# A change to a kernel

A Trainium2 kernel in raw Bass. Each change is traced through the code before it is run; then its result is given, and at the end why.

## The kernel

This version passes the check below. Parts that the changes do not touch are left out, as marked.

~~~python
from contextlib import ExitStack
import numpy as np
import concourse.bass as bass
from concourse import mybir
F32 = mybir.dt.float32
BF16 = mybir.dt.bfloat16
I32 = mybir.dt.int32
AX_X = mybir.AxisListType.X
ALU = mybir.AluOpType
ACT = mybir.ActivationFunctionType
P = 128
H = 128
# ... lines 13 to 15 left out
NT = -(-N // P)
NP = NT * P
N_ET = -(-E // P)
STEPS = N_ET + NT - 1
SC = -(-STEPS // P)
# ... lines 21 to 23 left out
SLOT = 264
# ... lines 25 to 32 left out
REGS = 8
# ... lines 34 to 51 left out
STAGES = {
    "l0": ("turn", "copy", "first", "relu", "second", "residual", *LN1, "affine", *LN2, *NORM2, "table"),
    "l1a": (*NORM0, "scale", "turn", "copy", "first", "bias", *NORM1, "relu", "hturn", *NORM2, "table", "hcopy",
            "second", "residual"),
    "l1b": (*NORM0, "scale", "load", "turn", "copy", "first", "bias", *NORM1, "residual", *LN1, "xturn", "xcopy",
            "parts", "table"),
    "l2": ("present", "turn", "copy", "first", "relu", "second", "residual", *LN1, "xturn", "xcopy", "parts", "table"),
    "l3": ("residual", *LN1, "store"),
}
LAYERS = tuple(STAGES)
PIECES = ("hi", "rest", "mid", "lo")
REGULAR = {
    "l0": ("turn", "copy", "first", "relu", "second", "residual", *LN1, "affine", *LN2, *NORM2, "table", *PIECES),
    "l1a": ("xturn", "xcopy", *NORM0, "scale", "turn", "copy", "first", "bias", *NORM1, "relu", "hturn", *NORM2, "table",
            "hi", "hcopy", "rest", "second", "mid", "residual", "lo"),
    "l1b": STAGES["l1b"],
    "l2": STAGES["l2"],
    "l3": STAGES["l3"],
}
DENSE = ("l0", "l1a", "l1b")
POS = 7
HALF = 4 * POS
REC_STEP, REC = 4, 64
WIN_EDGES = REC - REC_STEP + 1
PAIRS = NP // 4
# ... lines 77 to 86 stand in the diff
    def up(self):
        self.n += 1
        return 1
class Kit:
    pass
def gtiles(g):
    return range(START[g], START[g + 1])
def gslice(g):
    return slice(START[g], START[g + 1])
def wide(ap, c):
    return ap.rearrange("p (t c) -> p t c", c=c)
def spread(bias, n, c):
    return bias[:, 0:c].unsqueeze(1).to_broadcast([P, n, c])
def before_group(g):
    return g - 2 if g == NG - 1 else g - 1
def banks_of(g):
    return {NG - 2: (4, 5), NG - 1: (6, 7)}.get(g, (4, 5, 6, 7))
def low(g):
    return banks_of(g)[:len(banks_of(g)) // 2]
def high(g):
    return banks_of(g)[len(banks_of(g)) // 2:]
def region(buf, g, width, half=0):
    words = GMAX * H2 // (2 if g >= NG - 2 else 1)
    at0 = (words if g == NG - 1 else 0) + half * words // 2
# ... lines 111 to 138 left out
    due, tail, at = {}, [], 0
# ... lines 140 to 163 left out
class Plan:
    def __init__(self, k, layer, regular):
# ... lines 166 to 168 left out
        self.before = LAYERS[:LAYERS.index(layer)]
# ... lines 170 to 175 left out
        self.freed = k.sem("l0_freed") if layer == "l0" else self.summed
    def sem(self, stage):
        return self.k.sem(f"stage_{stage}")
# ... lines 179 to 193 left out
OUTPUTS = {"l0": ("l1a",), "l1a": ("l1b", "h1wr1"), "l1b": ("l2",), "l2": ("l3",)}
DENSE_OUTPUTS = {"l0": (), "l1a": ("h1wr1",), "l1b": ("l2", "nodes")}
# ... lines 196 to 200 left out
def place(s, banks, cols):
    return banks[s // PAIR % len(banks)][:, s % PAIR * H2:s % PAIR * H2 + cols]
def tensor_step(k, p, s, cols, n_banks, newest_ready):
    T = k.nc.tensor
# ... lines 205 to 217 left out
def vector_one_hots(k, p, s, locs):
    V, n = k.nc.vector, min(OH_BATCH, STEPS - s)
    if s + n > OH_RING:
        V.wait_ge(p.product, s + n - OH_RING)
    V.tensor_tensor(k.OH[:, s % OH_RING:s % OH_RING + n, :], k.IOTA.unsqueeze(1).to_broadcast([P, n, P]),
                    locs[:, s:s + n].unsqueeze(2).to_broadcast([P, n, P]), ALU.is_equal).then_inc(p.hot, 1)
def vector_add(k, p, s, cols, n_banks):
    V = k.nc.vector
# ... lines 226 to 231 left out
    dst = k.ACC[:, bass.ds(V.snap(k.ve_regs[s % REGS], min_val=0, max_val=(NT - 1) * SLOT), cols)]
    V.tensor_tensor(dst, dst, place(s, k.bank[:n_banks], cols), ALU.add).then_inc(p.added, 1)
# ... lines 234 to 248 left out
def gather(k, p, i, table, width, at=0):
# ... lines 250 to 252 left out
def turn(k, g, src, width, banks, sem):
    n = 0
    for j in gtiles(g):
        for b in range(width // P):
            t = k.nc.tensor.transpose(k.bank[banks[n // 4]][:, n % 4 * P:(n % 4 + 1) * P],
# ... lines 258 to 260 left out
def copy_out(k, g, dst, width, banks, sem):
    for b, lo in enumerate(range(0, GROUPS[g] * width, 512)):
        m = min(512, GROUPS[g] * width - lo)
        t = k.nc.scalar.copy(region(dst, g, width)[:, lo:lo + m], k.bank[banks[b]][:, 0:m])
    t.then_inc(sem, 1)
def copy_aux(k, g, banks, sem, dst=None):
    dst = k.AUX3[:, gslice(g), :] if dst is None else dst
    for b, q, n in parts(g, 4):
        t = k.nc.scalar.copy(dst[:, q:q + n, :], wide(k.bank[banks[b]][:, 0:n * P], P))
    t.then_inc(sem, 1)
def products(k, g, left, right, width, banks, sem):
    per = 512 // width
    for q in range(GROUPS[g]):
        for i, block in enumerate(left(q)):
            t = k.nc.tensor.matmul(k.bank[banks[q // per]][:, q % per * width:(q % per + 1) * width], block, right[i],
                                   start=i == 0, stop=i == len(right) - 1)
    t.then_inc(sem, 1)
def relu_bias(k, g, bias, sem):
    for b, q, n in parts(g, 4):
        t = k.nc.scalar.activation(region(k.HT, g, P)[:, q * P:(q + n) * P], k.bank[high(g)[b]][:, 0:n * P], ACT.Relu,
# ... lines 281 to 283 left out
    V, at0 = k.nc.vector, GMAX // 2 if g == NG - 1 else 0
# ... lines 285 to 293 left out
def vector_invert(k, p, g, stage):
    V = k.nc.vector
    V.reciprocal(k.RSTD[:, gslice(g)], k.RSTD[:, gslice(g)]).then_inc(k.order.sem, k.order.up())
    V.wait_ge(k.order.sem, k.order.n)
    V.scalar_tensor_tensor(k.NMR[:, gslice(g)], k.MV[:, gslice(g), 0], -1.0, k.RSTD[:, gslice(g)], ALU.mult,
                           ALU.mult).then_inc(p.sem(stage), 1)
def scalar_normalise(k, p, g, src, dst, stage):
    for j in gtiles(g):
        t = k.nc.scalar.activation(dst(j), src(j), ACT.Identity, bias=k.NMR[:, j:j + 1], scale=k.RSTD[:, j:j + 1])
    t.then_inc(p.sem(stage), 1)
def scalar_squares(k, p, g, which, src, width, stage):
    A, n = k.nc.scalar, k.junk
# ... lines 306 to 323 left out
def vector_h_norm(k, conv, g):
    V, o = k.nc.vector, k.order
    V.tensor_tensor(k.HN[:, conv, gslice(g)], k.SS[:, 2, gslice(g)], k.RN[:, 2, gslice(g)],
                    ALU.mult).then_inc(o.sem, o.up())
    V.wait_ge(o.sem, o.n)
    V.tensor_scalar(k.HN[:, conv, gslice(g)], k.HN[:, conv, gslice(g)], k.scal[:, 1 + conv:2 + conv], None,
                    ALU.mult).then_inc(o.sem, o.up())
def vector_scale(k, p, g, rows, conv, stage):
    V, o = k.nc.vector, k.order
    V.tensor_tensor(k.RN[:, 0, gslice(g)], k.RN[:, 0, gslice(g)], k.HN[:, conv, gslice(g)],
                    ALU.mult).then_inc(o.sem, o.up())
    V.wait_ge(o.sem, o.n)
    for j in gtiles(g):
        t = V.tensor_scalar(rows(j), rows(j), k.RN[:, 0, j:j + 1], None, ALU.mult)
    t.then_inc(p.sem(stage), 1)
def vector_normed_rows(k, p, g, src, dst, stage):
    for j in gtiles(g):
        t = k.nc.vector.tensor_scalar(dst(j), src(j), k.RN[:, 2, j:j + 1], None, ALU.mult)
    t.then_inc(p.sem(stage), 1)
def store(k, p, what, g, dst, src):
    if g >= 2:
        k.nc.sync.wait_ge(*p.stored(what, g - 2))
    k.nc.sync.dma_start(dst, src).then_inc(p.stored(what, g)[0], 16)
def tensor_l0(k, p):
    T = k.nc.tensor
    def node(stage, g):
# ... lines 350 to 354 left out
        elif stage == "first":
            T.wait_ge(*p.at("copy", g))
            for b, q, n in parts(g, 4):
                t = T.matmul(k.bank[high(g)[b]][:, 0:n * P], k.w1t0[:], region(k.ZT, g, P)[:, q * P:(q + n) * P],
# ... lines 359 to 372 left out
def vector_l0(k, p):
    V, o = k.nc.vector, k.order
    def node(stage, g):
        if stage == "residual":
            V.wait_ge(*p.at("second", g))
            V.wait_ge(k.sem("l0_aux_set"), NG)
            for b, q, n in parts(g, 4):
                v = k.AUX3[:, START[g] + q:START[g] + q + n, :]
                t = V.tensor_tensor(v, wide(k.bank[low(g)[b]][:, 0:n * H], H), v, ALU.add)
# ... lines 382 to 388 left out
        elif stage == "affine":
            v = k.AUX3[:, gslice(g), :]
            V.wait_ge(*p.at("normalise", g))
            V.tensor_tensor(v, v, spread(k.gam, GROUPS[g], H), ALU.mult).then_inc(o.sem, o.up())
# ... lines 393 to 429 left out
def scalar_l0(k, p):
    A = k.nc.scalar
    def node(stage, g):
        if stage == "copy":
# ... lines 434 to 464 left out
def gpsimd_l0(k, p):
    gpsimd_gathers(k, p, k.tab["l0"], H, 0)
# ... lines 467 to 470 left out
def tensor_l1a(k, p):
    T = k.nc.tensor
    def node(stage, g):
# ... lines 474 to 476 left out
        elif stage == "first":
            T.wait_ge(*p.at("copy", g))
# ... lines 479 to 497 left out
def vector_l1a(k, p):
    V = k.nc.vector
    def node(stage, g):
# ... lines 501 to 509 left out
        elif stage == "bias":
            V.wait_ge(*p.at("first", g))
            for b, q, n in parts(g, 2):
                j = START[g] + q
                t = V.tensor_tensor(k.ACC3[:, j:j + n, 0:H2], wide(k.bank[banks_of(g)[b]][:, 0:n * H2], H2),
# ... lines 515 to 533 left out
        elif stage == "residual":
# ... lines 535 to 537 left out
            for b, q, n in parts(g, 4):
                t = V.tensor_tensor(wide(region(k.HT, g, H)[:, q * H:(q + n) * H], H),
                                    wide(k.bank[low(g)[b]][:, 0:n * H], H), spread(k.bl1, n, H), ALU.add)
# ... lines 541 to 549 left out
def scalar_l1a(k, p):
    A = k.nc.scalar
    def node(stage, g):
# ... lines 553 to 560 left out
        elif stage == "copy":
# ... lines 562 to 593 left out
def sync_l1a(k, p):
    S = k.nc.sync
    for stage, g in [p.due[s] for s in sorted(p.due)] + p.tail:
# ... lines 597 to 599 left out
        elif stage == "residual":
            S.wait_ge(*p.at("residual", g))
            store(k, p, "h1wr1", g, table_rows(k.aux1, g), wide(region(k.HT, g, H), H))
def tensor_l1b(k, p):
    T = k.nc.tensor
    def node(stage, g):
# ... lines 606 to 608 left out
        elif stage == "first":
            T.wait_ge(*p.at("copy", g))
            products(k, g, lambda q: blocks(k.ZT, g, q, 2), [k.wl1[:, 0, :], k.wl1[:, 1, :]], H, low(g), p.sem(stage))
        elif stage == "xturn":
            T.wait_ge(*p.at("normalise", g))
            turn(k, g, k.xt, H, high(g), p.sem(stage))
# ... lines 615 to 624 left out
def vector_l1b(k, p):
    V = k.nc.vector
    def node(stage, g):
# ... lines 628 to 636 left out
        elif stage == "bias":
            V.wait_ge(*p.at("first", g))
            V.wait_ge(k.sem(f"load_h1wr1_{g % 2}"), 16 * (g // 2 + 1))
            for b, q, n in parts(g, 4):
                rows = k.rows3(g)[:, q:q + n, :]
                t = V.tensor_tensor(rows, wide(k.bank[low(g)[b]][:, 0:n * H], H), rows, ALU.add)
# ... lines 643 to 649 left out
        elif stage == "residual":
            V.wait_ge(*p.at("inverse1", g))
            for j in gtiles(g):
                t = V.scalar_tensor_tensor(k.row3(j), k.row3(j), k.RN[:, 1, j:j + 1], k.xt(j), ALU.mult, ALU.add)
# ... lines 654 to 660 left out
        elif stage == "table":
# ... lines 662 to 664 left out
            for b, q, n in parts(g, 2):
                j = START[g] + q
                both = wide(k.bank[banks_of(g)[b]][:, 0:n * H2], H2)
# ... lines 668 to 678 left out
def scalar_l1b(k, p):
    A = k.nc.scalar
    def node(stage, g):
# ... lines 682 to 689 left out
        elif stage == "copy":
# ... lines 691 to 704 left out
        elif stage == "xcopy":
            A.wait_ge(*p.at("xturn", g))
            copy_aux(k, g, high(g), p.sem(stage))
# ... lines 708 to 725 left out
def tensor_l2(k, p):
    T = k.nc.tensor
    def node(stage, g):
# ... lines 729 to 731 left out
        elif stage == "first":
            T.wait_ge(*p.at("copy", g))
            for b, q, n in parts(g, 4):
                o = k.bank[high(g)[b]][:, 0:n * P]
# ... lines 736 to 741 left out
        elif stage == "xturn":
            T.wait_ge(*p.at("normalise", g))
            turn(k, g, k.xt, H, high(g), p.sem(stage))
# ... lines 745 to 781 left out
def vector_l2(k, p):
    V, o = k.nc.vector, k.order
    def node(stage, g):
        if stage == "present":
# ... lines 786 to 788 left out
            for j in gtiles(g):
                t = V.tensor_scalar(k.ACC3[:, j, 0:H], k.ACC3[:, j, 0:H], k.ACC3[:, j, H:H + 1], None, ALU.mult)
            t.then_inc(p.sem(stage), 1)
        elif stage == "residual":
            V.wait_ge(*p.at("second", g))
            for b, q, n in parts(g, 4):
                V.tensor_tensor(k.ACC3[:, START[g] + q:START[g] + q + n, 0:H], wide(k.bank[low(g)[b]][:, 0:n * H], H),
# ... lines 796 to 805 left out
        elif stage == "table":
# ... lines 807 to 809 left out
            rows = wide(region(k.HT, g, H2), H2)
            for b, q, n in parts(g, 2):
                t = V.tensor_tensor(rows[:, q:q + n, :], wide(k.bank[banks_of(g)[b]][:, 0:n * H2], H2),
# ... lines 813 to 819 left out
    def message(i):
        if i < N_ET:
            V.wait_ge(*p.landed(i))
            rows = k.RG3[:, i % RING, UP:UP + H]
            V.scalar_tensor_tensor(rows, k.ww[:], k.WEIGHT[:, i:i + 1], rows, ALU.mult,
# ... lines 825 to 854 left out
def scalar_l2(k, p):
    A = k.nc.scalar
    def node(stage, g):
        if stage == "copy":
# ... lines 859 to 871 left out
        elif stage == "xcopy":
            A.wait_ge(*p.at("xturn", g))
            copy_aux(k, g, high(g), p.sem(stage))
# ... lines 875 to 879 left out
    for c in range(NCH):
# ... lines 881 to 887 left out
        A.copy(k.RG3[:, slot:slot + n, 0:H], wide(k.bank[BACK][:, 0:n * P], P)).then_inc(k.sem("l2_back_copied"), 1)
# ... lines 889 to 900 left out
def sync_l2(k, p):
# ... lines 902 to 906 left out
    def table(g):
        S.wait_ge(*p.at("table", g))
        store(k, p, "l3", g, table_rows(k.tab["l3"], g, 2), wide(region(k.HT, g, H2), H2))
    def load_mask(c):
        if c >= 2:
            S.wait_ge(k.sem("l2_scanned"), c - 1)
        S.dma_start(k.MASK[:, c % 2, :], k.mask_dram[0:1, c * 512:(c + 1) * 512].to_broadcast([P, 512])).then_inc(
# ... lines 914 to 929 left out
    T = k.nc.tensor
# ... lines 931 to 936 left out
def vector_l3(k, p):
    V = k.nc.vector
# ... lines 939 to 951 left out
    for g in range(NG):
        V.wait_ge(k.sem("l3_self"), g + 1)
        for b, q, n in parts(g, 4):
            j = START[g] + q
            t = V.tensor_tensor(k.ACC3[:, j:j + n, 0:H], wide(k.bank[k.pairs[g % 2][b]][:, 0:n * H], H),
# ... lines 957 to 968 left out
    A = k.nc.scalar
# ... lines 970 to 994 left out
LAYER_PROGRAMS = {
    "l0": (tensor_l0, vector_l0, scalar_l0, gpsimd_l0, sync_l0),
# ... lines 997 to 1001 left out
WINDOW_CHUNKS = ((0, 16), (16, SETS))
PIECE_CHUNKS = [(t, min(t + 4, NT)) for t in range(0, NT, 4)]
def tensor_windows(k):
    T = k.nc.tensor
    for c in range(SC):
        T.wait_ge(k.sem("win_compared"), c + 1)
        for s in range(SETS):
# ... lines 1009 to 1011 left out
    for cc in range(0, SETS // 2, 4):
        last = min(cc + 4, SETS // 2)
        T.wait_ge(k.sem("win_keyed"), 1 if 2 * last <= WINDOW_CHUNKS[0][1] else 2)
        if cc:
            T.wait_ge(k.sem("win_copied"), cc // 4)
        for pairs in range(cc, last):
            at = slice((pairs - cc) * P, (pairs - cc + 1) * P)
            T.matmul(k.bank[6][:, at], k.KW[:, 2 * pairs:2 * pairs + 2, :].rearrange("p h e -> p (h e)"), k.IDB,
                     start=True, stop=True)
            t = T.matmul(k.bank[7][:, at], k.SW[:, 2 * pairs:2 * pairs + 2, :].rearrange("p h e -> p (h e)"), k.IDB,
                         start=True, stop=True)
        t.then_inc(k.sem("win_turned"), 1)
def vector_windows(k):
    V, o = k.nc.vector, k.order
    def settled():
        V.wait_ge(o.sem, o.n)
    V.tensor_copy(k.FIRSTW[:], k.DROWS[:, :, 0]).then_inc(o.sem, o.up())
    V.tensor_copy(k.IDB, k.IDENT)
    V.memset(k.ones_b[:], 1.0)
    V.wait_ge(k.load_windows.sem, k.load_windows.n)
    settled()
    for c in range(SC):
# ... lines 1034 to 1040 stand in the diff
    V.tensor_scalar(k.WTK[:], k.WTK[:], -1.0, 0.0, ALU.add, ALU.max).then_inc(o.sem, o.up())
    settled()
    V.tensor_copy(k.WTKI[:], k.WTK[:]).then_inc(k.sem("win_boundary"), 1)
    for n, (a, b) in enumerate(WINDOW_CHUNKS):
        less = k.LTW[:, 0:(b - a) * P].rearrange("p (s e) -> p s e", e=P)
        V.wait_ge(k.sem(f"win_rows_{n}"), 16 * (b - a))
        V.tensor_tensor(less, k.BRW[:, a:b, :], k.THR[:, a:b].unsqueeze(2).to_broadcast([P, b - a, P]),
                        ALU.is_lt).then_inc(o.sem, o.up())
        settled()
        V.tensor_reduce(k.WCNT[:, a:b], less, AX_X, ALU.add).then_inc(o.sem, o.up())
        settled()
        V.scalar_tensor_tensor(k.WCNT[:, a:b], k.WTK[:, a:b], float(P), k.WCNT[:, a:b], ALU.mult,
                               ALU.add).then_inc(o.sem, o.up())
        settled()
        V.tensor_copy(k.WSTI[:, a:b], k.WCNT[:, a:b]).then_inc(o.sem, o.up())
        settled()
        V.tensor_scalar(k.WSTI[:, a:b], k.WSTI[:, a:b], 2, None, ALU.logical_shift_right).then_inc(k.sem("win_starts"), 1)
# ... lines 1058 to 1071 stand in the diff
                               ALU.add).then_inc(k.sem("win_keyed"), 1)
        if n + 1 < len(WINDOW_CHUNKS):
            V.wait_ge(k.sem("win_keyed"), n + 1)
def scalar_windows(k):
    A = k.nc.scalar
    def middle(i):
        a, b = PIECE_CHUNKS[i]
        A.wait_ge(k.sem("x_rest"), i + 1)
        A.copy(k.XP0[:, a:b, 1, :], k.R1[i % 4][:, 0:b - a, :]).then_inc(k.sem("x_mid"), 1)
    for i, (a, b) in enumerate(PIECE_CHUNKS):
        A.copy(k.XP0[:, a:b, 0, :], k.X[:, a:b, :]).then_inc(k.sem("x_hi"), 1)
        if i:
# ... lines 1084 to 1090 stand in the diff
def gpsimd_windows(k):
    G = k.nc.gpsimd
    def rest(i):
        a, b = PIECE_CHUNKS[i]
        G.wait_ge(k.sem("x_hi"), i + 1)
        if i >= 4:
            G.wait_ge(k.sem("x_lo"), i - 3)
        G.tensor_tensor(k.R1[i % 4][:, 0:b - a, :], k.X[:, a:b, :], k.XP0[:, a:b, 0, :],
                        ALU.subtract).then_inc(k.sem("x_rest"), 1)
    def lowest(i):
        a, b = PIECE_CHUNKS[i]
        G.wait_ge(k.sem("x_mid"), i + 1)
        G.tensor_tensor(k.XP0[:, a:b, 2, :], k.R1[i % 4][:, 0:b - a, :], k.XP0[:, a:b, 1, :],
                        ALU.subtract).then_inc(k.sem("x_lo"), 1)
    def gathers(name, dst, table, index, a, b):
        for s in range(a, b):
            G.indirect_dma_start(dst[:, s, :], None, table,
                                 bass.IndirectOffsetOnAxis(ap=index[:, s:s + 1], axis=0)).then_inc(k.sem(name), 16)
    half = len(PIECE_CHUNKS) // 2
    for i in range(half):
# ... lines 1111 to 1119 left out
    for i in range(half, len(PIECE_CHUNKS)):
# ... lines 1121 to 1123 left out
HALVES = {"l0": 1, "l1a": 1, "l1b": 2}
N_SUMS = {"l0": 2, "l1a": 4, "l1b": 2}
# ... lines 1126 to 1128 left out
def slab(k, layer, j):
    return k.slabs[layer][j % len(k.slabs[layer])]
# ... lines 1131 to 1140 left out
def tensor_sums(k, p, j, q, moving):
    T, n = k.nc.tensor, N_SUMS[p.layer]
    if q == 0 and p.layer == "l0":
        T.wait_ge(k.sem("l0_slab"), j + 1)
    if q in (0, HALF // POS) and p.layer != "l0":
# ... lines 1146 to 1148 left out
    for s in range(POS * q, POS * q + POS):
        for m, b in enumerate(sums_banks(p, j)):
            t = T.matmul(k.bank[b][:, 0:3 * H].rearrange("p (k c) -> p k c", c=H), slab(k, p.layer, j)[:, s, :],
                         moving(s, m), start=s == 0, stop=s == NT - 1)
    if q in (HALF // POS - 1, POS - 1):
        t.then_inc(p.product, 1)
def sums_of(k, p, j):
    b = sums_banks(p, j)
    return k.PS[:, b[0]:b[-1] + 1, 0:3 * H].rearrange("p b (k c) -> p b c k", c=H)
def load_slab(k, layer, j, h):
    if j < NT:
        a, b = ((0, HALF), (HALF, NT))[h]
        k.nc.sync.dma_start(slab(k, layer, j)[:, a:b, :].rearrange("p s d -> p (s d)"),
                            k.counts_dram[j][:, a * P:b * P]).then_inc(slab_landed(k, layer, j, h)[0], 16)
def row_pieces_hi(k, p, g, dst, src, stage):
    k.nc.scalar.copy(dst, src).then_inc(p.sem(stage), 1)
def row_pieces_rest(k, p, g, dst, src, piece, stage):
    k.nc.vector.tensor_tensor(dst, src, piece, ALU.subtract).then_inc(p.sem(stage), 1)
def tensor_counts(k, j, u):
    T, unit, half = k.nc.tensor, UNITS * j + u, 2 * j + u // 4
    T.wait_ge(k.sem("l0_onehot"), half + 1)
# ... lines 1170 to 1181 stand in the diff
    def node(stage, g):
        if stage == "turn":
            T.wait_ge(p.summed, START[g + 1])
            if before_group(g) >= 0:
                T.wait_ge(*p.at("residual", before_group(g)))
            turn(k, g, gbuf_row(k, 0, H), H, low(g), p.sem(stage))
        elif stage == "first":
            T.wait_ge(*p.at("copy", g))
            for b, q, n in parts(g, 4):
                t = T.matmul(k.bank[high(g)[b]][:, 0:n * P], k.w1t0[:], region(k.ZT, g, P)[:, q * P:(q + n) * P],
                             start=True, stop=True)
            t.then_inc(p.sem(stage), 1)
        elif stage == "second":
            T.wait_ge(*p.at("relu", g))
            products(k, g, lambda q: blocks(k.HT, g, q), [k.w2t0[:]], H, low(g), p.sem(stage))
    tensor_windows(k)
    T.wait_ge(k.load_weights.sem, k.load_weights.n)
    for u in range(UNITS):
        tensor_counts(k, 0, u)
    T.wait_ge(k.sem("x_lo"), len(PIECE_CHUNKS))
    for n in range(POS * NT):
        j, q = divmod(n, POS)
        if j + 1 < NT:
            for u in UNITS_AT[q]:
                tensor_counts(k, j + 1, u)
        tensor_sums(k, p, j, q, lambda s, m: k.XP0[:, s, :, :])
        for stage, g in p.due.get(n, ()):
            node(stage, g)
    for stage, g in p.tail:
        node(stage, g)
def dense_vector_l0(k, p):
    V, o = k.nc.vector, k.order
# ... lines 1214 to 1225 stand in the diff
        g, row = group_of(j), gbuf_row(k, 0, H)(j)
        V.wait_ge(p.product, 2 * j + 2)
        if j == START[g] and g >= 2:
            V.wait_ge(*p.at("lo", g - 2))
        V.tensor_reduce(row, sums_of(k, p, j)[:, 0], AX_X, ALU.add).then_inc(p.freed, 1)
        V.wait_ge(p.freed, j + 1)
        V.scalar_tensor_tensor(row, k.X[:, j, :], k.scal[:, 0:1], row, ALU.mult, ALU.add).then_inc(p.summed, 1)
    def node(stage, g):
        aux = gbuf(k, g, H, H2)
        if stage == "sum":
            sum_up(START[g])
        elif stage == "residual":
            V.wait_ge(*p.at("second", g))
            for b, q, n in parts(g, 4):
                t = V.tensor_tensor(aux[:, q:q + n, :], wide(k.bank[low(g)[b]][:, 0:n * H], H),
                                    spread(k.b2_0, n, H), ALU.add)
# ... lines 1242 to 1250 left out
        elif stage == "affine":
            V.wait_ge(*p.at("normalise", g))
            V.tensor_tensor(aux, aux, spread(k.gam, GROUPS[g], H), ALU.mult).then_inc(o.sem, o.up())
# ... lines 1254 to 1265 left out
            vector_floor(k, p, g, 2, stage)
        elif stage == "inverse2":
            V.wait_ge(*p.at("root2", g))
            vector_inverse(k, p, g, 2, stage)
        elif stage == "table":
            V.wait_ge(*p.at("inverse2", g))
            vector_h_norm(k, 0, g)
            vector_normed_rows(k, p, g, k.xt, gbuf_row(k, 0, H), stage)
        elif stage == "rest":
            V.wait_ge(*p.at("hi", g))
            row_pieces_rest(k, p, g, aux, gbuf(k, g, 0, H), k.XB[:, gslice(g), 0, :], stage)
        elif stage == "lo":
            V.wait_ge(*p.at("mid", g))
            row_pieces_rest(k, p, g, k.XB[:, gslice(g), 2, :], aux, k.XB[:, gslice(g), 1, :], stage)
    V.wait_ge(k.load_weights.sem, k.load_weights.n)
    V.wait_ge(k.load_x.sem, k.load_x.n)
# ... lines 1282 to 1288 stand in the diff
        j, q = divmod(n, POS)
# ... lines 1290 to 1298 stand in the diff
        node(stage, g)
def dense_scalar_l0(k, p):
    A = k.nc.scalar
    def counts(j, u):
        unit, banks = UNITS * j + u, k.count_banks[(UNITS * j + u) % 2]
        A.wait_ge(k.sem("l0_counted"), unit + 1)
# ... lines 1305 to 1313 stand in the diff
            A.wait_ge(*p.at("turn", g))
            copy_out(k, g, k.ZT, H, low(g), p.sem(stage))
        elif stage == "relu":
            A.wait_ge(*p.at("first", g))
            relu_bias(k, g, k.b1_0, p.sem(stage))
        elif stage == "deviation":
            A.wait_ge(*p.at("stats", g))
            scalar_deviation(k, p, g, stage)
        elif stage == "normalise":
            A.wait_ge(*p.at("invert", g))
            scalar_normalise(k, p, g, gbuf_row(k, H, H2), gbuf_row(k, H, H2), stage)
        elif stage == "deviation2":
            A.wait_ge(*p.at("stats2", g))
            scalar_deviation(k, p, g, stage)
        elif stage == "normalise2":
            A.wait_ge(*p.at("invert2", g))
# ... lines 1330 to 1355 left out
def dense_gpsimd_l0(k, p):
# ... lines 1357 to 1359 left out
    for j in range(NT):
        own = slab(k, "l0", j)[:, j, :]
        G.wait_ge(k.sem("l0_slab_units"), UNITS * (j + 1))
        G.tensor_tensor(own, own, k.IDB, ALU.add).then_inc(k.sem("l0_slab"), 1)
def dense_sync_l0(k, p):
    S = k.nc.sync
    for dst, src in ((k.loc_dram[0], k.LOC), (k.loc_dram[1], k.LOCEND), (k.bases_dram, k.BASES)):
        S.dma_start(dst, src).then_inc(k.sem("park"), 16)
    for j in range(NT):
        S.wait_ge(k.sem("l0_slab"), j + 1)
        S.dma_start(k.counts_dram[j], slab(k, "l0", j).rearrange("p s d -> p (s d)")).then_inc(slab_stored(k, j)[0], 16)
    S.wait_ge(k.sem("l0_counted"), UNITS * NT)
# ... lines 1372 to 1375 left out
def dense_tensor_l1a(k, p):
    T = k.nc.tensor
    def node(stage, g):
        if stage == "xturn":
            if before_group(g) >= 0:
                T.wait_ge(*p.at("xcopy", before_group(g)))
            turn(k, g, k.xt, H, high(g), p.sem(stage))
# ... lines 1383 to 1387 left out
        elif stage == "first":
            T.wait_ge(*p.at("copy", g))
# ... lines 1390 to 1406 left out
def dense_vector_l1a(k, p):
    V = k.nc.vector
# ... lines 1409 to 1414 left out
    def node(stage, g):
# ... lines 1416 to 1427 left out
        elif stage == "bias":
            V.wait_ge(*p.at("first", g))
            for b, q, n in parts(g, 2):
                t = V.tensor_tensor(gbuf(k, g, 0, H2)[:, q:q + n, :], wide(k.bank[banks_of(g)[b]][:, 0:n * H2], H2),
# ... lines 1432 to 1453 left out
        elif stage == "residual":
# ... lines 1455 to 1457 left out
            for b, q, n in parts(g, 4):
                t = V.tensor_tensor(wide(region(k.HT, g, H)[:, q * H:(q + n) * H], H),
                                    wide(k.bank[low(g)[b]][:, 0:n * H], H), spread(k.bl1, n, H), ALU.add)
# ... lines 1461 to 1472 left out
def dense_scalar_l1a(k, p):
    A = k.nc.scalar
    def node(stage, g):
        if stage == "xcopy":
            A.wait_ge(*p.at("xturn", g))
            A.wait_ge(p.summed, START[g] + 1)
            copy_aux(k, g, high(g), p.sem(stage), gbuf(k, g, H, H2))
# ... lines 1480 to 1485 left out
        elif stage == "copy":
# ... lines 1487 to 1523 left out
def dense_sync_l1a(k, p):
    S, ahead = k.nc.sync, len(k.slabs["l1a"])
    def node(stage, g):
        if stage == "residual":
            S.wait_ge(*p.at("residual", g))
            store(k, p, "h1wr1", g, table_rows(k.aux1, g), wide(region(k.HT, g, H), H))
# ... lines 1530 to 1546 left out
    for dst, src in ((k.LOC, k.loc_dram[0]), (k.LOCEND, k.loc_dram[1]), (k.BASES, k.bases_dram)):
        S.dma_start(dst, src).then_inc(k.sem("park"), 16)
    for stage, g in p.tail:
        node(stage, g)
def dense_tensor_l1b(k, p):
    T = k.nc.tensor
    def node(stage, g):
# ... lines 1554 to 1558 left out
        elif stage == "first":
            T.wait_ge(*p.at("copy", g))
            products(k, g, lambda q: blocks(k.ZT, g, q, 2), [k.wl1[:, 0, :], k.wl1[:, 1, :]], H, low(g), p.sem(stage))
        elif stage == "xturn":
            T.wait_ge(*p.at("normalise", g))
            turn(k, g, k.xt, H, high(g), p.sem(stage))
# ... lines 1565 to 1576 left out
def dense_vector_l1b(k, p):
    V = k.nc.vector
    def sum_up(j):
        g = group_of(j)
        V.wait_ge(p.product, 2 * j + 2)
        if j == START[g] and g >= 2:
            V.wait_ge(*p.stored("nodes", g - 2))
# ... lines 1584 to 1586 left out
    def node(stage, g):
# ... lines 1588 to 1598 left out
        elif stage == "bias":
            V.wait_ge(*p.at("first", g))
            V.wait_ge(k.sem(f"load_h1wr1_{g % 2}"), 16 * (g // 2 + 1))
            for b, q, n in parts(g, 4):
                rows = k.rows3(g)[:, q:q + n, :]
                t = V.tensor_tensor(rows, wide(k.bank[low(g)[b]][:, 0:n * H], H), rows, ALU.add)
# ... lines 1605 to 1611 left out
        elif stage == "residual":
            V.wait_ge(*p.at("inverse1", g))
            for j in gtiles(g):
                t = V.scalar_tensor_tensor(k.row3(j), k.row3(j), k.RN[:, 1, j:j + 1], k.xt(j), ALU.mult, ALU.add)
# ... lines 1616 to 1622 left out
        elif stage == "table":
# ... lines 1624 to 1626 left out
            for b, q, n in parts(g, 2):
                both = wide(k.bank[banks_of(g)[b]][:, 0:n * H2], H2)
# ... lines 1629 to 1639 left out
def dense_scalar_l1b(k, p):
    A = k.nc.scalar
    def node(stage, g):
# ... lines 1643 to 1648 left out
        elif stage == "copy":
# ... lines 1650 to 1663 left out
        elif stage == "xcopy":
            A.wait_ge(*p.at("xturn", g))
            copy_aux(k, g, high(g), p.sem(stage), gbuf(k, g, H, H2))
# ... lines 1667 to 1673 left out
def dense_sync_l1b(k, p):
# ... lines 1675 to 1680 left out
    def table(g):
        S.wait_ge(*p.at("table", g))
        store(k, p, "l2", g, table_rows(k.tab["l2"], g), k.out3(g))
        store(k, p, "nodes", g, k.nodes_dram[:, gslice(g), :], gbuf(k, g, 0, H2))
    def load_nodes(g):
        S.wait_ge(*p.stored("nodes", g))
# ... lines 1687 to 1716 left out
DENSE_PROGRAMS = {
    "l0": (dense_tensor_l0, dense_vector_l0, dense_scalar_l0, dense_gpsimd_l0, dense_sync_l0),
# ... lines 1719 to 1732 left out
def prep_tensor(k, a):
    T = k.nc.tensor
# ... lines 1735 to 1740 left out
    for b, v in ((1, k.BK), (2, k.FL), (3, k.CE)):
        t = T.matmul(k.bank[b][:, 0:2 * P], v.to_broadcast([P, P]), k.SHIFT2, start=True, stop=True)
# ... lines 1743 to 1755 left out
def prep_vector(k, a):
    V, o, col, TK, BK = k.nc.vector, k.prep_order, k.col, k.TK, k.BK
# ... lines 1758 to 1763 left out
    V.tensor_scalar(k.KROW, k.IOTA, 1.0, float(P), ALU.add, ALU.mult).then_inc(o.sem, o.up())
# ... lines 1765 to 1775 left out
    V.tensor_scalar(col(2600, P), k.BROWF, k.BOUND, None, ALU.is_lt, ALU.add, accum_out=k.CNT).then_inc(o.sem, o.up())
    settled()
    V.scalar_tensor_tensor(BK, TK, float(P), k.CNT, ALU.mult, ALU.add).then_inc(o.sem, o.up())
# ... lines 1779 to 1784 left out
    V.tensor_scalar(BP, BK, float(P - 1), None, ALU.add).then_inc(o.sem, o.up())
# ... lines 1786 to 1801 left out
    V.tensor_tensor(NSTEP, ROWC[:, 0:NT], ROWF[:, P:P + NT], ALU.subtract)
    V.memset(ONEROW, 1.0)
    V.tensor_tensor(DIFF, ROWF[:, 0:NT], ROWF[:, P:P + NT], ALU.subtract).then_inc(o.sem, o.up())
    settled()
    V.tensor_tensor(NSTEP, NSTEP, NOTEMPTY, ALU.mult).then_inc(o.sem, o.up())
    settled()
    V.tensor_tensor_scan(TEND, ONEROW, NSTEP, 0.0, ALU.mult, ALU.add)
    V.tensor_tensor(DIFF, DIFF, NSTEP, ALU.subtract).then_inc(o.sem, o.up())
    settled()
    JS, IS, JC, SUB, ISUM = col(4200, SC), col(4210, SC), col(4220, SC), col(4230, SC), col(4240, SC)
    for c in range(SC):
# ... lines 1813 to 1816 left out
        V.tensor_tensor_reduce(out=col(4800 + 64 * c, NT), in0=GE, in1=DIFF, scale=1.0, scalar=0.0, op0=ALU.mult,
# ... lines 1818 to 1822 left out
    V.tensor_scalar(ISF, IS, float(N_ET - 1), None, ALU.min)
    V.tensor_scalar(JC, JS, float(NT - 1), float(SLOT), ALU.min, ALU.mult)
    V.tensor_scalar(SUB, JS, float(P), None, ALU.mult).then_inc(o.sem, o.up())
# ... lines 1826 to 1829 left out
    V.tensor_tensor(k.APART, k.AHEAD, k.ZT[:, 0:ROWS].bitcast(I32), ALU.subtract).then_inc(o.sem, o.up())
# ... lines 1831 to 1846 left out
    V.tensor_scalar(k.SLF[:, 0:SC], SLI, float(SLOT), None, ALU.mult)
# ... lines 1848 to 1851 left out
    V.scalar_tensor_tensor(k.SRC3, k.SRC[:], 2.0, k.TYPE, ALU.mult, ALU.add).then_inc(k.sem("prep_src3"), 1)
    V.tensor_tensor(k.NEQ, k.ZT[:, 0:ROWS].bitcast(I32), k.DPREV, ALU.not_equal).then_inc(o.sem, o.up())
    settled()
    V.tensor_scalar(k.NEQ, k.NEQ, -2.0, 1.0, ALU.mult, ALU.add).then_inc(o.sem, o.up())
    settled()
    V.tensor_scalar(k.MASKV, k.NEQ, BIG, None, ALU.mult).then_inc(k.sem("prep_mask"), 1)
    V.wait_ge(k.sem("gather_step_rows"), 16 * 2 * SC)
    for c in range(SC):
        t = V.tensor_scalar(k.LC[:, c * P:(c + 1) * P], k.DCUR[:, c * P:(c + 1) * P], SUB[:, c:c + 1], None, ALU.subtract)
# ... lines 1861 to 1863 left out
    V.scalar_tensor_tensor(k.LE, k.LC, 1.0, NE, ALU.add, ALU.mult).then_inc(o.sem, o.up())
    settled()
    V.tensor_scalar(k.LE, k.LE, -1.0, None, ALU.add).then_inc(k.sem("prep_places"), 1)
    for n, dst in enumerate((k.LOC, k.LOCEND)):
        for h in range(2):
            c0, c1 = (0, 4) if h == 0 else (4, SC)
            V.wait_ge(k.sem("prep_places_turned"), 2 * n + h + 1)
            V.tensor_copy(dst[:, c0 * P:c1 * P], k.bank[2 * n + h][:, 0:(c1 - c0) * P]).then_inc(k.sem("prep_tables"), 1)
def prep_sync(k, a):
    S = k.nc.sync
    def load(count, dst, src):
        S.dma_start(dst, src).then_inc(count.sem, 16)
        count.n += 16
    def row(w, *srcs):
        at = 0
        for s in srcs:
            n = s.shape[-1]
            load(k.load_weights, w[:, at:at + n], s.to_broadcast([P, n]))
            at += n
    load(k.load_src, k.SRC[:], a["src_cols"])
    load(k.load_dst, k.CST[:], a["consts"])
# ... lines 1885 to 1890 left out
    load(k.load_windows, k.THR16, a["thresholds"].to_broadcast([P, SETS * P]))
# ... lines 1892 to 1924 left out
SRC_A, SRC_B, SLAB = NT * 384, 4 * NT * 64, NT * 64
# ... lines 1926 to 1930 left out
    e.wait_ge(k.store_src3.sem, 32)
def build(nc, a, out):
    ctx = ExitStack()
    with ctx:
        k = Kit()
        k.nc, k.out = nc, out
        named, scope = {}, [ctx]
        def sem(name):
            if name not in named:
                named[name] = scope[-1].enter_context(nc.semaphore(name))
            return named[name]
        def sb(name, shape, dt=F32):
            return ctx.enter_context(nc.sbuf_tensor(name, shape, dt))
        def dram(name, shape, dt=F32):
            return nc.dram_tensor(name, shape, dt, kind="Internal").ap()
        k.sem = sem
# ... lines 1947 to 1953 stand in the diff
        k.WEIGHT = sb("edge_weights", [P, N_ET])
        k.FLAG = sb("irregular", [1, 1], I32)
        k.one_eps = sb("one_plus_eps", [P, 1])
        k.ST = sb("bn_parts", [P, GMAX, 6])
        k.MV = sb("mean_var", [P, NT, 2])
        k.RSTD = sb("rstd", [P, NT])
        k.NMR = sb("neg_mean_rstd", [P, NT])
        k.SS = sb("sumsq", [P, 3, NT])
        k.NRM = sb("norms", [P, 3, NT])
# ... lines 1963 to 1968 stand in the diff
        at = lambda a, n: k.ARENA[:, a:a + n]
        k.ACC, k.RG = at(0, NT * SLOT), at(NT * SLOT, RING * SLOT)
        k.OH = at(NT * SLOT + RING * SLOT, OH_RING * P).rearrange("p (s e) -> p s e", e=P)
        park = at(PARK, 2 * ROWS + ROWS + 512)
        k.LOC, k.LOCEND = park[:, 0:ROWS], park[:, ROWS:2 * ROWS]
        k.BASES = park[0:2, 2 * ROWS:3 * ROWS].bitcast(I32)
        k.MASK = park[:, 3 * ROWS:].bitcast(BF16).rearrange("p (n e) -> p n e", e=512)
        sa = at(0, SRC_A)
        sb_ = at(SRC_A, SRC_B)
        slab_at = lambda v, a: v[:, a:a + SLAB].bitcast(BF16).rearrange("p (s d) -> p s d", d=P)
        k.XP0 = sa[:, 0:NT * 192].bitcast(BF16).rearrange("p (t k c) -> p t k c", k=3, c=H)
        k.XB = sb_[:, 0:NT * 192].bitcast(BF16).rearrange("p (t k c) -> p t k c", k=3, c=H)
        k.XP1 = sa.bitcast(BF16).rearrange("p (t k c) -> p t k c", k=3, c=H2)
        k.H1 = wide(sa, 384)[:, :, 0:H2]
        k.GB = at(SRC_A + SRC_B, 2 * 4 * H2).rearrange("p (n t c) -> p n t c", n=2, c=H2)
        k.R1 = [at(SRC_A + SRC_B + n * 512, 512).rearrange("p (t c) -> p t c", c=H) for n in range(4)]
        k.slabs = {"l0": [slab_at(sa, NT * 192 + n * SLAB) for n in range(2)],
# ... lines 1986 to 1998 stand in the diff
        k.BRW = sb_[:, 4 * SETS * 64:6 * SETS * 64].bitcast(I32).rearrange("p (s e) -> p s e", e=P)
        k.LTW = sb_[:, 0:SETS * 64].bitcast(BF16)
# ... lines 2001 to 2006 stand in the diff
            BF16).rearrange("p (s e) -> p s e", e=REC) for n in range(2))
        k.IDENT, k.SHIFT2, k.IOTA = k.CST[:, 0:P], k.CST[:, 0:2 * P], k.CST[:, 2 * P:3 * P]
        k.STEPNO, k.BOUND = k.CST[:, 3 * P:3 * P + SC], k.CST[:, 3 * P + SC:3 * P + SC + 1]
# ... lines 2010 to 2016 stand in the diff
        k.bank = [k.PS[:, b, :] for b in range(8)]
        k.pairs = ((4, 5), (6, 7))
        k.xt = lambda j: k.X[:, j, :]
        k.aux = lambda j: k.AUX3[:, j, :]
        k.acc = lambda w: lambda j: k.ACC3[:, j, 0:w]
        k.rows3 = lambda g: wide(region(k.HT, g, H), H)
        k.out3 = lambda g: wide(region(k.HT, g, H, 1), H)
        k.row3 = lambda j: k.rows3(group_of(j))[:, j - START[group_of(j)], :]
        k.SCAN = [k.JUNK[:, 2 * n:2 * n + 2, :].rearrange("p a b -> p (a b)") for n in range(2)]
        k.w1t0, k.w2t0, k.b1_0 = sb("l0_w1t", [P, H]), sb("l0_w2t", [P, H]), sb("l0_b1", [P, 1])
        k.b2_0, k.gam, k.bet = sb("l0_b2", [P, H]), sb("l0_gamma", [P, H]), sb("l0_beta", [P, H])
        k.scal = sb("scalars", [P, 3])
        k.wl0, k.wr0, k.bl0, k.bl1 = sb("l1_wl0", [P, H2]), sb("l1_wr0", [P, H2]), sb("l1_bl0", [P, H2]), sb("l1_bl1", [P, H])
        k.wl1, k.wr1 = sb("l1_wl1", [P, 2, H]), sb("l1_wr1", [P, 2, H])
        k.wms, k.ww, k.bm = sb("l2_wm", [P, 2, H]), sb("l2_ww", [P, H]), sb("l2_bm", [P, H])
        k.w1_2, k.b1_2, k.w2_2, k.b2_2 = sb("l2_w1", [P, 2, H]), sb("l2_b1", [P, 1]), sb("l2_w2", [P, H]), sb("l2_b2", [P, H])
        k.wdc, k.bdc, k.wst, k.bs = sb("l3_wdc", [P, 2, H]), sb("l3_bdc", [P, H2]), sb("l3_wst", [P, H]), sb("l3_bs", [P, H])
        k.tab = {"l0": a["x"], "l1a": dram("tab_l1a", [NP, H]), "l1b": dram("tab_l1b", [NP, H2]),
# ... lines 2035 to 2087 left out
            common = set(named)
            with ExitStack() as own:
                scope.append(own)
                program(regular)
                scope.pop()
            for name in set(named) - common:
                del named[name]
        with nc.If(irregular == 0):
            branch(True)
        with nc.Else():
            branch(False)
def kernel(**k):
    import concourse.bacc as bacc
    from concourse.bass_utils import run_bass_kernel_spmd as run
    def padded(v, n, fill):
        v = np.asarray(v)
        return np.concatenate([v, np.full((n - v.shape[0],) + v.shape[1:], fill, v.dtype)])
# ... lines 2105 to 2111 stand in the diff
    consts[:, 3 * P:3 * P + SC] = np.arange(SC)[None, :] * P + np.arange(P)[:, None]
    consts[:, 3 * P + SC] = P * (np.arange(P) + 1)
    never = float(2 * ROWS)
    consts[:, 3 * P + SC + 1:3 * P + 2 * SC + 1] = np.array(NEWEST + [never] * (ROWS - STEPS)).reshape(SC, P).T
# ... lines 2116 to 2122 stand in the diff
        "x": padded(k["x"], NP, 0), "src_cols": tiles(src), "type_cols": tiles(k["edge_type_2"]),
        "dst_rows": edge_rows(dst), "next_rows": edge_rows(dst[1:]),
        "prev_rows": edge_rows(np.concatenate([np.full(1, NO_NODE, dst.dtype), dst])),
        "ahead_rows": padded(dst[WIN_EDGES:], ROWS * P, 2 * NO_NODE).reshape(ROWS, P),
        "records": np.concatenate([rows_of(dst, NO_NODE), rows_of(src, 0)], axis=1).astype(np.int32),
        "thresholds": window.T.reshape(1, -1).astype(np.int16),
        "weight_cols": tiles(k["edge_weight"]), "consts": consts,
        "l0_w1t": k["L0_gnn_W1"].T, "l0_w2t": k["L0_gnn_W2"].T, "l0_b1": r("L0_gnn_b1"), "l0_b2": r("L0_gnn_b2"),
        "l0_gamma": r("L0_gnn_gamma"), "l0_beta": r("L0_gnn_beta"), "l0_eps": r("L0_gnn_eps"),
        "l1_scale0": r("L1_gnn_scale0"), "l1_scale1": r("L1_gnn_scale1"),
        "l1_wl0": k["L1_gnn_Wl0"], "l1_wr0": k["L1_gnn_Wr0"], "l1_wl1": k["L1_gnn_Wl1"], "l1_wr1": k["L1_gnn_Wr1"],
        "l1_bl0": r("L1_gnn_bl0"), "l1_bl1": r("L1_gnn_bl1"),
        "l2_wm": k["L2_gnn_Wm"], "l2_bm": r("L2_gnn_bm"), "l2_w1": k["L2_gnn_W1"], "l2_b1": r("L2_gnn_b1"),
        "l2_w2": k["L2_gnn_W2"], "l2_b2": r("L2_gnn_b2"),
        "l3_wdt": k["L3_gnn_W_data"].T, "l3_wct": k["L3_gnn_W_control"].T, "l3_wst": k["L3_gnn_W_self"].T,
        "l3_bd": r("L3_gnn_b_data"), "l3_bc": r("L3_gnn_b_control"), "l3_bs": r("L3_gnn_b_self"),
    }
    arrays = {n: np.ascontiguousarray(v) for n, v in arrays.items()}
# ... lines 2141 to 2145 left out
~~~

## The check

Each version is built for the chip and then run in the instruction-level simulator with its race detector on. The run must end, and the outputs must be finite and agree with the reference within bounds. A version can fail by a data race, a semaphore race, a deadlock, NaN or inf, wrong values, a read of memory that it has not written, or a refusal by the build. The simulator fills memory that was never written with NaN and refuses most reads of bytes that still belong to an earlier tile.

## Change 1, to the kernel above

~~~diff
--- before.py
+++ after.py
@@ -77,10 +77,10 @@
 SETS = 2 * -(-PAIRS // P)
 TILE_PAIRS = P // 4
 HALF_PAIRS = TILE_PAIRS // 2
-KEYS = 2 * NT
+KEYS = 4 * NT
 UNITS = 8
 UNITS_AT = ((0, 1), (2,), (3,), (4, 5), (6,), (7,), ())
-ONEHOT_RING = 3
+KEY_RING, OHS_RING = 2, 3
 class Count:
     def __init__(self, sem):
         self.sem, self.n = sem, 0
@@ -1034,7 +1034,9 @@
         if c >= 3:
             V.wait_ge(k.sem("win_counted"), c - 2)
         V.tensor_scalar(k.CMPW[c % 3], k.THR16, k.FIRSTW[:, c:c + 1], None, ALU.is_gt).then_inc(k.sem("win_compared"), 1)
-    V.tensor_copy(k.IOTA16, k.IOTA.unsqueeze(2).to_broadcast([P, P, HALF_PAIRS]))
+    V.tensor_copy(k.IOTA16[:, 0:P, :], k.IOTA.unsqueeze(2).to_broadcast([P, P, HALF_PAIRS]))
+    V.tensor_scalar(k.IOTA16[:, P:KEYS, :], k.IOTA[:, 0:KEYS - P].unsqueeze(2).to_broadcast([P, KEYS - P, HALF_PAIRS]),
+                    float(P), None, ALU.add)
     V.wait_ge(k.sem("win_counted"), SC)
     V.tensor_reduce(k.WTK[:], wide(k.bank[5][:, 0:SETS * SC], SC), AX_X, ALU.add).then_inc(o.sem, o.up())
     settled()
@@ -1058,14 +1060,15 @@
     for n, (a, b) in enumerate(WINDOW_CHUNKS):
         m = (b - a) * REC
         dst, src = k.RECW[:, a:b, 0:REC], k.RECW[:, a:b, REC:2 * REC]
-        rel, far, key, high, low7 = (x[:, 0:m] for x in (k.WREL, k.WFAR, k.WKEY, k.WHIGH, k.WLOW))
+        rel, rel4, far, key, high, low7 = (x[:, 0:m] for x in (k.WREL, k.WREL4, k.WFAR, k.WKEY, k.WHIGH, k.WLOW))
         V.wait_ge(k.sem(f"win_records_{n}"), 16 * (b - a))
         V.tensor_tensor(wide(rel, REC), dst, k.THR[:, a:b].unsqueeze(2).to_broadcast([P, b - a, REC]), ALU.subtract)
+        V.tensor_tensor(wide(rel4, REC), dst, k.THR4[:, a:b].unsqueeze(2).to_broadcast([P, b - a, REC]), ALU.subtract)
         V.tensor_scalar(wide(high, REC), src, 7, None, ALU.logical_shift_right)
         V.tensor_scalar(wide(low7, REC), src, P - 1, None, ALU.bitwise_and).then_inc(o.sem, o.up())
         settled()
         V.scalar_tensor_tensor(far, rel, -1.0, rel, ALU.add, ALU.mult)
-        V.scalar_tensor_tensor(key, high, 2.0, rel, ALU.mult, ALU.add).then_inc(o.sem, o.up())
+        V.scalar_tensor_tensor(key, high, 4.0, rel4, ALU.mult, ALU.add).then_inc(o.sem, o.up())
         V.tensor_copy(k.SW[:, a:b, :], wide(low7, REC))
         settled()
         V.scalar_tensor_tensor(k.KW[:, a:b, :], wide(far, REC), 1024.0, wide(key, REC), ALU.mult,
@@ -1084,7 +1087,7 @@
             middle(i - 1)
     middle(len(PIECE_CHUNKS) - 1)
     for cc in range(0, SETS // 2, 4):
-        n = (min(cc + 4, SETS // 2) - cc) * P
+        n = min((cc + 4) * P, PAIRS) - cc * P
         A.wait_ge(k.sem("win_turned"), cc // 4 + 1)
         A.copy(k.KT[:, cc * P:cc * P + n], k.bank[6][:, 0:n])
         A.copy(k.ST16[:, cc * P:cc * P + n], k.bank[7][:, 0:n]).then_inc(k.sem("win_copied"), 1)
@@ -1170,12 +1173,10 @@
     if unit >= 2:
         T.wait_ge(k.sem("l0_slab_units"), unit - 1)
     for i in range(4):
-        c = (4 * u + i) % HALF_PAIRS
-        for h in range(2):
-            at, bank = slice(REC * h, REC * h + REC), k.bank[k.count_banks[unit % 2][h]]
-            t = T.matmul(bank[:, 0:8 * NT].rearrange("p (s d) -> p s d", d=8)[:, :, 2 * i:2 * i + 2],
-                         k.OHS[half % ONEHOT_RING][at, :, c],
-                         k.KEY[half % ONEHOT_RING][at, :, c].rearrange("p (s r) -> p s r", r=2), start=True, stop=True)
+        c, bank = (4 * u + i) % HALF_PAIRS, k.bank[k.count_banks[unit % 2][i // 2]]
+        t = T.matmul(bank[:, 0:8 * NT].rearrange("p (s d) -> p s d", d=8)[:, :, 4 * (i % 2):4 * (i % 2) + 4],
+                     k.OHS[half % OHS_RING][:, :, c],
+                     k.KEY[half % KEY_RING][:, :, c].rearrange("p (s d) -> p s d", d=4), start=True, stop=True)
     t.then_inc(k.sem("l0_counted"), 1)
 def dense_tensor_l0(k, p):
     T = k.nc.tensor
@@ -1214,12 +1215,12 @@
     def one_hots(half):
         if half >= 2 * NT:
             return
-        if half >= ONEHOT_RING:
-            V.wait_ge(k.sem("l0_counted"), 4 * (half - ONEHOT_RING + 1))
+        if half >= KEY_RING:
+            V.wait_ge(k.sem("l0_counted"), 4 * (half - KEY_RING + 1))
         at = slice(half * HALF_PAIRS, (half + 1) * HALF_PAIRS)
-        V.tensor_tensor(k.KEY[half % ONEHOT_RING], k.IOTA16[:, 0:KEYS, :],
+        V.tensor_tensor(k.KEY[half % KEY_RING], k.IOTA16[:, 0:KEYS, :],
                         k.KT[:, at].unsqueeze(1).to_broadcast([P, KEYS, HALF_PAIRS]), ALU.is_equal)
-        V.tensor_tensor(k.OHS[half % ONEHOT_RING], k.IOTA16,
+        V.tensor_tensor(k.OHS[half % OHS_RING], k.IOTA16[:, 0:P, :],
                         k.ST16[:, at].unsqueeze(1).to_broadcast([P, P, HALF_PAIRS]),
                         ALU.is_equal).then_inc(k.sem("l0_onehot"), 1)
     def sum_up(j):
@@ -1282,7 +1283,7 @@
     vector_windows(k)
     V.wait_ge(k.sem("win_copied"), -(-SETS // 8))
     V.wait_ge(k.sem("park"), 16 * 3)
-    for half in range(ONEHOT_RING):
+    for half in range(KEY_RING):
         one_hots(half)
     V.wait_ge(k.sem("x_lo"), len(PIECE_CHUNKS))
     for n in range(POS * NT):
@@ -1290,9 +1291,10 @@
         if q == 0:
             if 0 < j <= START[NG - 2]:
                 sum_up(j - 1)
-            one_hots(2 * j + 3)
         elif q == 3:
             one_hots(2 * j + 4)
+        elif q == 6:
+            one_hots(2 * j + 5)
         for stage, g in p.due.get(n, ()):
             node(stage, g)
     for stage, g in p.tail:
@@ -1305,9 +1307,9 @@
         if u == 0 and j >= 2:
             A.wait_ge(p.product, 2 * (j - 1))
             A.wait_ge(*slab_stored(k, j - 2))
-        nodes = slab(k, "l0", j)[:, :, 16 * u:16 * u + 16].rearrange("p s (i h r) -> p s i h r", h=2, r=2)
-        for h in range(2):
-            t = A.copy(nodes[:, :, :, h, :], k.bank[banks[h]][:, 0:8 * NT].rearrange("p (s i r) -> p s i r", i=4, r=2))
+        for b in range(2):
+            t = A.copy(slab(k, "l0", j)[:, :, 16 * u + 8 * b:16 * u + 8 * b + 8],
+                       k.bank[banks[b]][:, 0:8 * NT].rearrange("p (s d) -> p s d", d=8))
         t.then_inc(k.sem("l0_slab_units"), 1)
     def node(stage, g):
         if stage == "copy":
@@ -1947,7 +1949,7 @@
         k.X = sb("x_nodes", [P, NT, H])
         k.ARENA = sb("arena", [P, ARENA])
         k.SRC = sb("src_cols", [P, N_ET], I32)
-        k.CST = sb("consts", [P, 3 * P + 3 * SC + 1 + NT + SETS])
+        k.CST = sb("consts", [P, 3 * P + 3 * SC + 1 + NT + 2 * SETS])
         k.ZT = sb("zt", [P, GMAX * H2])
         k.HT = sb("ht", [P, GMAX * H2])
         k.JUNK = sb("junk", [P, 4, H2])
@@ -1963,6 +1965,7 @@
         k.RN = sb("rnorms", [P, 3, NT])
         k.HN = sb("h_norm", [P, 2, NT])
         k.ones, k.eps_col = sb("ones", [P, 1]), sb("ln_eps", [P, 1])
+        k.IDB = sb("identity_bf16", [P, P], BF16)[:, :]
         k.ones_b, k.FIRSTW = sb("ones_bf16", [P, 1], BF16), sb("row_firsts", [P, SC])
         k.WTK, k.WTKI = sb("win_row", [P, SETS]), sb("win_row_index", [P, SETS], I32)
         k.WCNT, k.WSTI = sb("win_start", [P, SETS]), sb("win_record_index", [P, SETS], I32)
@@ -1986,13 +1989,12 @@
                    "l1a": [slab_at(sb_, NT * 192), slab_at(park, 0)],
                    "l1b": [slab_at(sb_, n * SLAB) for n in range(4)]}
         tables = sa[:, NT * 192 + 2 * SLAB:]
-        k.KT, k.ST16 = (tables[:, n * SETS * 32:(n + 1) * SETS * 32].bitcast(BF16) for n in range(2))
-        k.IOTA16 = tables[:, SETS * 64:SETS * 64 + P * 8].bitcast(BF16).rearrange("p (v c) -> p v c", c=HALF_PAIRS)
-        k.IDB = tables[:, SETS * 64 + P * 8:SETS * 64 + P * 8 + 64].bitcast(BF16)
+        k.KT, k.ST16 = (tables[:, n * PAIRS // 2:(n + 1) * PAIRS // 2].bitcast(BF16) for n in range(2))
+        k.IOTA16 = tables[:, PAIRS:PAIRS + KEYS * 8].bitcast(BF16).rearrange("p (v c) -> p v c", c=HALF_PAIRS)
         k.KEY = [park[:, n * KEYS * 8:(n + 1) * KEYS * 8].bitcast(BF16).rearrange("p (v c) -> p v c", c=HALF_PAIRS)
-                 for n in range(ONEHOT_RING)]
+                 for n in range(KEY_RING)]
         k.OHS = [sb_[:, NT * 192 + n * P * 8:NT * 192 + (n + 1) * P * 8].bitcast(BF16).rearrange(
-            "p (v c) -> p v c", c=HALF_PAIRS) for n in range(ONEHOT_RING)]
+            "p (v c) -> p v c", c=HALF_PAIRS) for n in range(OHS_RING)]
         k.count_banks = ((2, 3), (5, 7))
         k.THR16 = sb_[:, 0:SETS * 64].bitcast(mybir.dt.int16)
         k.CMPW = [sb_[:, (n + 1) * SETS * 64:(n + 2) * SETS * 64].bitcast(BF16) for n in range(3)]
@@ -2001,6 +2003,7 @@
         k.WLOW = sb_[:, 0:1024].bitcast(I32)
         scratch = sb_[:, SETS * 64:]
         k.WREL, k.WFAR, k.WKEY, k.WHIGH = (scratch[:, n * 1024:(n + 1) * 1024] for n in range(4))
+        k.WREL4 = sb_[:, 6 * SETS * 64:6 * SETS * 64 + 1024]
         k.WHIGH = k.WHIGH.bitcast(I32)
         k.RECW = sa[:, NT * 192:NT * 192 + SETS * P].bitcast(I32).rearrange("p (s e) -> p s e", e=P)
         k.KW, k.SW = (sa[:, NT * 192 + SETS * P + n * SETS * 32:NT * 192 + SETS * P + (n + 1) * SETS * 32].bitcast(
@@ -2010,7 +2013,8 @@
         k.AT_MOST = k.CST[:, 3 * P + SC + 1:3 * P + 2 * SC + 1]
         k.AT_LEAST = k.CST[:, 3 * P + 2 * SC + 1:3 * P + 3 * SC + 1]
         k.END_BY = k.CST[:, 3 * P + 3 * SC + 1:3 * P + 3 * SC + 1 + NT]
-        k.THR = k.CST[:, 3 * P + 3 * SC + 1 + NT:]
+        k.THR = k.CST[:, 3 * P + 3 * SC + 1 + NT:3 * P + 3 * SC + 1 + NT + SETS]
+        k.THR4 = k.CST[:, 3 * P + 3 * SC + 1 + NT + SETS:]
         k.ACC3, k.RG3 = wide(k.ACC[:, :], SLOT), wide(k.RG[:, :], SLOT)
         k.AUX3 = k.ACC3[:, :, UP:UP + H]
         k.PS = ctx.enter_context(nc.psum_tensor("banks", [P, 8, 512], F32))
@@ -2105,7 +2109,7 @@
     src, dst = np.asarray(k["src"]), np.asarray(k["dst"])
     tiles = lambda v: padded(v, N_ET * P, 0).reshape(N_ET, P).T
     edge_rows = lambda v: padded(v, ROWS * P, NO_NODE).reshape(ROWS, P)
-    consts = np.zeros((P, 3 * P + 3 * SC + 1 + NT + SETS), np.float32)
+    consts = np.zeros((P, 3 * P + 3 * SC + 1 + NT + 2 * SETS), np.float32)
     consts[:, 0:P] = np.eye(P)
     consts[:, P:2 * P] = np.eye(P, k=1)
     consts[:, 2 * P:3 * P] = np.arange(P)
@@ -2116,7 +2120,8 @@
     consts[:, 3 * P + 2 * SC + 1:3 * P + 3 * SC + 1] = np.array(OLDEST + [-1] * (ROWS - STEPS)).reshape(SC, P).T
     consts[:, 3 * P + 3 * SC + 1:3 * P + 3 * SC + 1 + NT] = [DONE_BY[START.index(t + 1) - 1] if t + 1 in START else never for t in range(NT)]
     window = 2 * (np.arange(SETS)[None, :] % 2 + 2 * np.arange(P)[:, None] + 2 * P * (np.arange(SETS)[None, :] // 2))
-    consts[:, 3 * P + 3 * SC + 1 + NT:] = window
+    consts[:, 3 * P + 3 * SC + 1 + NT:3 * P + 3 * SC + 1 + NT + SETS] = window
+    consts[:, 3 * P + 3 * SC + 1 + NT + SETS:] = window - window % 4
     rows_of = lambda v, fill: np.lib.stride_tricks.sliding_window_view(padded(v, E + 2 * REC, fill), REC)[:E + REC:REC_STEP]
     r = lambda name: np.asarray(k[name]).reshape(1, -1)
     arrays = {
~~~

### Trace

1. The diff, hunk by hunk.
 - Constants: `KEYS` goes from `2 * NT` to `4 * NT`; `ONEHOT_RING = 3` splits into `KEY_RING, OHS_RING = 2, 3`.
 - `vector_windows`: `IOTA16` is filled in two writes. `rel4` is added from `THR4`, and `key` becomes `high * 4 + rel4`.
 - `scalar_windows`: the copy width into `KT` and `ST16` is limited by `PAIRS`.
 - `tensor_counts`: one 128-row matmul per column, writing four-wide slots in two count banks.
 - `one_hots`: ring indices and the `l0_counted` wait change.
 - `dense_vector_l0`: the preload becomes `range(KEY_RING)`. The q = 0 call of `2 * j + 3` goes, q = 3 keeps `2 * j + 4`, and q = 6 gains `2 * j + 5`.
 - `counts` in the Scalar program: copy layout.
 - `build`: `CST` grows by `SETS`, `IDB` gets its own tensor, `KT`/`ST16`/`IOTA16`/`KEY` are re-laid, `OHS` takes `OHS_RING`, and `WREL4`, `THR`, `THR4` are set.
 - Host: `consts` gains the `THR4` columns.

2. Sizes. `tensor_sums` runs `s` over `POS * q` to `POS * q + POS` for q 0..6 and stops at `s == NT - 1`, so NT = 49. Then PAIRS = 1568, SETS = 26, HALF_PAIRS = 16 and KEYS = 196.

3. Does the table area hold the wider `IOTA16`? `tables` begins at 49·192 + 2·3136 = 15680 of 18816 words, leaving 3136. `KT` and `ST16` take 784 each, and `IOTA16` takes 196·8 = 1568. The sum is exactly 3136. `KW`/`SW` end at 9408 + 3328 + 1664 = 14400, below it. This fits.

4. `KEY` in `park`: 2·1568 = 3136 words, exactly the l1a slab already placed by `slab_at(park, 0)`. The parked tables under it are saved first, as `V.wait_ge(k.sem("park"), 16 * 3)` precedes the first `one_hots`. `OHS` is unmoved and ends at 9408 + 3072 = 12480 of 12544.

5. `WREL4` occupies words 9984..11007 of `sb_`. `BRW` ends at 6·26·64 = 9984, so the two touch without overlap. Its m is at most 16·64 = 1024. The later `OHS` writes into those words come from Vector too, after the `key` instruction's increment was waited for through `settled()`. Whether unprinted prep code uses those words is not visible.

6. Are the key values right? Host `window` equals 4c + 2h for column c and half h, so `window - window % 4` is 4c and `rel4` lies in 0..3 for a valid record. Keys run 0..195, exact in bf16. A record outside its window has `far` at least 2, so 2048 is added and no key matches. `IOTA16[:, P:KEYS]` covers 128..195 from 68 entries. The values hold.

7. Copy widths: cc = 0, 4, 8 give 512, and cc = 12 gives 1568 − 1536 = 32. The columns `one_hots` reads end at 98·16 = 1568, so all are written.

8. Matmul layout: for i = 0..3 the bank is `i // 2`, at offset `4 * (i % 2)`. The node is 16u + 8·(i // 2) + 4·(i % 2) + d. Scalar copies bank b to `16 * u + 8 * b`, eight wide. These agree. Output per bank is 392 fp32, below 512. Every matmul has `start=True` and nothing accumulates across columns, so the Trainium skill's PSUM page rule that the bits of a whole bank are cleared does no harm.

9. `IDB` is written by `V.tensor_copy(k.IDB, k.IDENT)` and used under the same name; its bytes are no longer shared. The space growth is 256 + 104 bytes, and the total cannot be formed because `ARENA` and `E` are left out.

10. Ring wait: half h needs `l0_counted >= 4 * (h - 1)`, the end of half h − 2, which last used `KEY` slot h % 2. `OHS` slot h % 3 was last used by h − 3, covered by the same wait. As a wait for slots it is right.

11. Which halves are issued, and when? Before the change: preload 0, 1, 2; j = 0 issues 3 at q = 0 and 4 at q = 3; j = 1 issues 5 and 6. Every half appears once. After the change: preload `range(KEY_RING)` gives 0 and 1. At j = 0, q = 0 issues nothing, q = 3 issues half 4 and q = 6 issues half 5. At j = 1 come 6 and 7, and at j = 47 come 98 and 99, which return. Does any line issue halves 2 and 3? The printed lines of the preload and the loop are contiguous, and 2j + 4 and 2j + 5 start at 4 and 5. No call has half 2 or 3.

12. Following TensorE. `for u in range(UNITS): tensor_counts(k, 0, u)` uses halves 0 and 1, waiting for `l0_onehot` 1 and 2, both supplied. `l0_counted` reaches 8. Then n = 0 (j = 0, q = 0) takes `UNITS_AT[0]` = (0, 1) and calls `tensor_counts(k, 1, 0)`: unit 8, half 2. It meets `T.wait_ge(k.sem("l0_onehot"), half + 1)`, that is 3, while the semaphore stands at 2.

13. Following Vector. After the preload it waits for `x_lo`, which Scalar and GpSimd produce from `X` without counts. At n = 0 no sum is taken because j = 0. At n = 3 it calls `one_hots(4)`: 4 ≥ 2, so `V.wait_ge(k.sem("l0_counted"), 4 * (4 - 2 + 1))` asks for 12. The value is 8, and the next four units belong to half 2, which TensorE will not start.

14. Could something else release either side? `l0_onehot` is raised only by the `OHS` instruction in `one_hots`, behind that wait in Vector's in-order stream. `l0_counted` is raised only at the end of `tensor_counts`. A stage in `p.due` at n < 3 could not help, since it increments neither. The cycle is closed: TensorE wants 3 with 2 present, Vector wants 12 with 8 present.

15. Weighing: layout, values and ring reuse hold on the printed lines. The missing halves 2 and 3 stop the regular branch at its second slab on every schedule, before any output. The remaining doubt is that the runtime branch choice rests on inputs and code left out. The forecast is a hang between TensorE and Vector in dense l0.

Verdict before the run: it deadlocks (chance of passing: 4 in 100).

### Result

The version deadlocked.

~~~text
DeadlockException: Deadlock detected!
simulate(): machine quiescent with 41 timeline(s) still parked — deadlock:
  core 0 I-5656: parked on SemWait { wait: SyncWait { sync_type: semaphore, id: 155, ant_name: Some("l0_counted"), wait_mode: sem_ge_imm, wait_value: Some(12), wait_reg: None }, receive_overhead_ns: 7 }
  core 0 I-609: parked on SemWait { wait: SyncWait { sync_type: semaphore, id: 148, ant_name: Some("l0_onehot"), wait_mode: sem_ge_imm, wait_value: Some(3), wait_reg: None }, receive_overhead_ns: 12 }
  core 0 I-6946: parked on SemWait { wait: SyncWait { sync_type: semaphore, id: 155, ant_name: Some("l0_counted"), wait_mode: sem_ge_imm, wait_value: Some(9), wait_reg: None }, receive_overhead_ns: 8 }
[cut]
~~~

## Trying a fix

Steps 11 to 14 found it: `l0_counted` at 12 is Vector's wait in `one_hots(4)`, `l0_onehot` at 3 TensorE's for half 2; 9 fits Scalar's unit 8. The printed message is cut. The preload must issue halves 2 and 3, before `one_hots(4)`.

~~~diff
--- before.py
+++ after.py
@@ -1284,5 +1284,5 @@
     V.wait_ge(k.sem("win_copied"), -(-SETS // 8))
     V.wait_ge(k.sem("park"), 16 * 3)
-    for half in range(KEY_RING):
+    for half in range(4):
         one_hots(half)
     V.wait_ge(k.sem("x_lo"), len(PIECE_CHUNKS))
~~~

Halves 2 and 3 now wait for `l0_counted` 4 and 8, which TensorE supplies from the first slab before its `x_lo` wait. Each later half is issued at least a slot before its use. The risk is that Scalar's counts of slab 0, in left-out lines, wait for something after the preload, or that `WREL4` or the wider `IOTA16` lands on live words. Both seem unlikely. Chance of passing: 86 in 100.

The patched version passed the check.

The run confirms that issuing halves 2 and 3 in the preload ends the deadlock, with the change's other lines kept; the patched version was not run on a chip. The patch cures the fault: it supplies the missing halves and removes no wait. It gives up no part of the change. The forecast's risk about Scalar's counts of slab 0 was a guess at left-out lines, and the pass did not bear it out.

## Why change 1 failed

The deciding rule comes from the code: past the preloaded halves, `l0_onehot` and `l0_counted` are each raised only behind a wait on the other, so with halves 2 and 3 issued by no line both engines stop. Before the change, the preload of three and `one_hots(2 * j + 3)` at j = 0 supplied halves 2 and 3. The Trainium skill's page on debugging hangs lists unsatisfiable waits as a cause, so a chip taking this branch would hang too (not run).

The trace in hindsight. Step 11 decided it by listing the issued halves, and steps 12 to 14 closed the cycle; these steps hold. Step 15's doubt about the runtime branch is settled: the regular branch was entered. Step 5 left open whether unprinted prep code uses the `WREL4` words, and step 9 could not form the space total because lines are left out; the patched version, which keeps both, passed the check. The trace did not follow Scalar's wait in `counts`, which only follows from the cycle.

To carry over. When a ring's depth also sets the preload count and the loop's issue offsets change, list every index issued by preload and loop, and confirm that each index in use appears exactly once, in the order of use, and that the waits in front of it need nothing that its own consumer has yet to do.
